# A change to a kernel

A Trainium2 kernel in raw Bass. Each change is traced through the code before it is run; then its result is given, and at the end why.

## The inputs

From the reference program:

~~~python
kernel_name = 'mk_vit_tower_d1_tok_img768_r4_2c705b'
~~~

The reference program's inputs, by name, type and shape:

~~~text
x: float32 [32, 3, 96, 96]
L0_tok_W1: float32 [768, 768]
L0_tok_b1: float32 [768]
L0_tok_W2: float32 [768, 192]
L0_tok_b2: float32 [192]
L0_attn_W_qkv: float32 [192, 4608]
L0_attn_b_qkv: float32 [4608]
L0_attn_W_proj: float32 [1536, 192]
L0_attn_b_proj: float32 [192]
L0_ffn_gate_weight: float32 [16, 192]
L0_ffn_Wg: float32 [16, 768, 192]
L0_ffn_Wu: float32 [16, 768, 192]
L0_ffn_Wd: float32 [16, 192, 768]
L0_ffn_Ws_g: float32 [384, 192]
L0_ffn_Ws_u: float32 [384, 192]
L0_ffn_Ws_d: float32 [192, 384]
~~~

## The kernel

This version passes the check below. Parts that the changes do not touch are left out, as marked.

~~~python
from contextlib import ExitStack
import concourse.bass as bass
import concourse.mybir as mybir
F32 = mybir.dt.float32
F32R = mybir.dt.float32r
BF16 = mybir.dt.bfloat16
U32 = mybir.dt.uint32
ACT = mybir.ActivationFunctionType
ALU = mybir.AluOpType
AX = mybir.AxisListType
IMAGES, SEQ, D = 32, 36, 192
N = IMAGES * SEQ
PATCH = 16
IN_DIM = 3 * PATCH * PATCH
HID = 768
HEADS = 8
QKV = HEADS * D
E, F_EXP, TOP_K, F_SH = 16, 768, 2, 384
CAP = N * TOP_K // E
EPS = 1e-5
G = 288
NG = N // G
T = 96
NT = G // T
KI = IN_DIM // 128
KH = HID // 128
DM, DR = 128, D - 128
PAIR = 72
BP = 4
NB = G // 9 // BP
BW = BP * PAIR
NQK = 24
HC = CAP // 2
KF = F_EXP // 128
KS = F_SH // 128
ROUNDS = CAP // 8
LN_LINKS = 13
QP = 2 * QKV + QKV
WC = 768
NQC = 2 * QKV // WC
XC = KI // 2
NA = N // 2
ds = bass.ds
def wait(eng, sem, value):
    if not isinstance(value, int) or value > 0:
        eng.wait_ge(sem, value)
class Chain:
    def __init__(self, eng, sem, start=0):
        self.eng, self.sem, self.n, self.off = eng, sem, start, 0
    def __call__(self, ins):
        self.n += 1
        ins.then_inc(self.sem, 1)
        self.eng.wait_ge(self.sem, self.off + self.n)
    def loop(self, turn, per):
        self.n, self.per, self.off = 0, per, turn * per
    def end(self):
        assert self.n == self.per, (self.n, self.per)
def in_parts(pe, out, x, w, start, stop, w_stationary=False):
    (xh, xl, xs), (wh, wl, whh, wrl) = x, w
    passes = [(xh, wh), (xl, wh), (xh, wl), (xs, whh), (xs[0:DR], wrl)]
    for n, (a, b) in enumerate(passes):
        a, b = (b, a) if w_stationary else (a, b)
        ins = pe.matmul(out, a, b, start=(start and n == 0), stop=(stop and n == len(passes) - 1))
    return ins
class Pick:
    def __init__(self, dve, scores, tops, topi, s_top):
        self.dve, self.scores, self.tops, self.topi, self.s_top, self.n = dve, scores, tops, topi, s_top, 0
    def steps(self, count):
        dve = self.dve
        for n in range(self.n, self.n + count):
            rs8 = slice(8 * (n // 3), 8 * (n // 3) + 8)
            if n % 3 == 0:
                ins = dve.max(self.tops[:, rs8], self.scores)
            elif n % 3 == 1:
                ins = dve.max_index(self.topi[:, rs8], self.tops[:, rs8], self.scores)
            else:
                ins = dve.match_replace(self.scores, self.tops[:, rs8], self.scores, -1.0)
            ins.then_inc(self.s_top, 1)
            dve.wait_ge(self.s_top, n + 1)
        self.n += count
# ... lines 81 to 101 left out
LN_LINKS = 6
OWNER = "AAAAAAAADADADADADADADADA" + "AD"
RING = len(OWNER)
RING_BANKS = [2, 3, 4, 5]
SCORE_BANKS = [2, 3, 0]
NSB = len(SCORE_BANKS)
PICKS_2 = [0, 0, 3, 3, 3, 3, 3, 6]
PICKS_3 = [3, 3, 3, 3, 3, 3, 3, 0]
AHEAD = 2
def owned(who, i):
    return OWNER[:i].count(who)
def vit_moe_kernel(nc, xT, W1, b1, W2, b2, Wqp, bqk, Wv, bv, bp, blocks, gateT, Wgu, Wd, Wsgu, Wsd, out):
    with ExitStack() as ctx:
        def sb(name, shape, dt=F32):
            return ctx.enter_context(nc.sbuf_tensor(name, shape, dt))
        def sem(name):
            return ctx.enter_context(nc.semaphore(name))
        out_rows = out.rearrange("a b c -> (a b) c")
        v_dram = nc.dram_tensor("v_scratch", [N, QKV], F32, kind="Internal").ap()
        x3_dram = nc.dram_tensor("x3_scratch", [N, D], F32, kind="Internal").ap()
# ... lines 122 to 134 left out
        B = [ctx.enter_context(nc.psum_tensor(f"bank{i}", [128, 512], F32)) for i in range(6)]
        ps67 = ctx.enter_context(nc.psum_tensor("bank67", [128, 1024], F32))
# ... lines 137 to 148 left out
        s_rexp = sem("s_rexp")
        s_sc = sem("s_sc")
        s_rone = sem("s_rone")
        s_topA = sem("s_topA")
# ... lines 153 to 159 left out
        def sb(name, shape, dt=F32):
            return attn.enter_context(nc.sbuf_tensor(name, shape, dt))
# ... lines 162 to 171 left out
        def logits(pe, out, ts):
            pe.matmul(out, gm[:, :], x3Tm[:, ts], start=True, stop=False)
            return pe.matmul(out, gr[:, :], x3Tr[:, ts], start=False, stop=True)
        def load_raw(sp, c):
            cs = ds(c * WC, WC)
            wait(sp, s_spm, c)
            sp.dma_start(raw[0][:, 0:WC], Wqp[0:DM, cs]).then_inc(s_rawm, 16)
            wait(sp, s_spr, c)
            sp.dma_start(raw[1][0:DR, 0:WC], Wqp[DM:D, cs]).then_inc(s_rawr, 16)
            sp.dma_start(raw[1][DR:128, 0:WC], Wqp[DM:D, cs]).then_inc(s_rawr, 16)
        def high_parts(act, c, parts, at):
            cs = ds(at * WC, WC)
            act.wait_ge(s_rawm, 16 * c + 16)
            act.activation(parts[0][:, cs], raw[0][:, 0:WC], ACT.Copy).then_inc(s_him, 1)
            act.wait_ge(s_rawr, 32 * c + 32)
            act.activation(parts[2][:, cs], raw[1][:, 0:WC], ACT.Copy).then_inc(s_hir, 1)
        def low_main(pool, c, parts, at):
            cs = ds(at * WC, WC)
            pool.wait_ge(s_him, c + 1)
            pool.tensor_tensor(parts[1][:, cs], raw[0][:, 0:WC], parts[0][:, cs].bitcast(F32),
                               ALU.subtract).then_inc(s_spm, 1)
        def low_rest(pool, c, parts, at):
            cs = ds(at * WC, WC)
            pool.wait_ge(s_hir, c + 1)
            pool.tensor_tensor(parts[3][:, cs], raw[1][0:DR, 0:WC], parts[2][0:DR, cs].bitcast(F32),
                               ALU.subtract).then_inc(s_spr, 1)
        with ExitStack() as st:
            def sb(name, shape, dt=F32):
                return st.enter_context(nc.sbuf_tensor(name, shape, dt))
            def sem(name):
                return st.enter_context(nc.semaphore(name))
# ... lines 203 to 253 left out
                def load_x(g):
                    sp.dma_start(xraw[:, :, :], xT[g]).then_inc(s_x, 16)
# ... lines 256 to 279 left out
                def stores(g):
                    for t in range(NT):
                        sp.wait_ge(s_vsb, g * 9 + 3 * t + 3)
                        sp.dma_start(v_dram[ds(g * G + t * T, T), :], vtok[0:T, t, :]).then_inc(s_vout[t], 16)
# ... lines 284 to 303 left out
                def copies(g):
                    pool.wait_ge(s_x2d, g * 2 + 2)
                    for o, i in ((x2h, x2gh), (x2l, x2gl), (x2s, x2gs)):
                        pool.tensor_copy(o[:, ds(g * G, G)], i[:, :]).then_inc(s_x2T, 1)
                def x_low(g):
                    for c in range(2):
                        ks = slice(c * XC, (c + 1) * XC)
                        pool.wait_ge(s_xh, 2 * g + c + 1)
                        pool.tensor_tensor(xl[:, ks, :], xraw[:, ks, :], xh[:, ks, :].bitcast(F32),
                                           ALU.subtract).then_inc(s_xl, 1)
# ... lines 314 to 324 left out
            def _(pe):
                def tok1(g):
                    for m in range(KH):
                        if isinstance(g, int) and g == 0:
                            pe.wait_ge(s_w1l, m + 1)
                        elif m == 0:
# ... lines 331 to 333 left out
                        for n, (w, x, k) in enumerate(parts):
                            if isinstance(g, int) and g == 0 and m == 0 and n % (3 * XC) == 0:
                                pe.wait_ge(s_xl0, k // XC + 1)
                            ins = pe.matmul(B[m % 2][:, 0:G], w[:, m, k, :], x[:, k, :],
                                            start=(n == 0), stop=(n == len(parts) - 1))
                        ins.then_inc(s_tok1, 1)
                def tok2(g):
                    pe.wait_ge(s_hT, g * KH + KH)
                    wait(pe, s_hsum, g)
                    for t in range(NT):
                        for k in range(KH):
                            ins = pe.matmul(tok_ps[:, t, :], hT[:, k, t * T:(t + 1) * T], w2[:, k, :],
                                            start=(k == 0), stop=(k == KH - 1))
                    ins.then_inc(s_tok2, 1)
# ... lines 348 to 382 left out
                def hidden(g, m):
                    act.wait_ge(s_tok1, g * KH + m + 1)
                    act.activation(hT[:, m, :], B[m % 2][:, 0:G], ACT.Relu, bias=b1s[:, m:m + 1]).then_inc(s_hT, 1)
                def root(g):
                    act.wait_ge(s_var, g + 1)
                    act.activation(std[:, :], ve[:, :], ACT.Sqrt).then_inc(s_std, 1)
                def turned(g):
                    act.wait_ge(s_x2ps, g + 1)
                    wait(act, s_x2T, g * 3)
                    act.activation(x2gh[:, :], B[2][:, 0:G], ACT.Copy).then_inc(s_x2a, 1)
                    act.activation(x2gs[0:DR, :], B[3][0:DR, 0:G], ACT.Copy).then_inc(s_x2a, 1)
                def x_high(g):
                    act.wait_ge(s_x, 16 * g + 16)
                    for c in range(2):
                        ks = slice(c * XC, (c + 1) * XC)
                        act.activation(xh[:, ks, :], xraw[:, ks, :], ACT.Copy).then_inc(s_xh, 1)
                def w1_high(m):
                    act.wait_ge(s_w1[m], 16)
                    act.activation(w1h[:, m, :, :], w1[:, m, :, :], ACT.Copy).then_inc(s_w1h, 1)
                def turn(g):
                    hidden(g + 1, 0)
                    root(g)
                    for m in range(1, KH):
                        hidden(g + 1, m)
                        if m == 3:
                            high_parts(act, g, qk_parts, g)
                    turned(g)
# ... lines 410 to 484 left out
        def items(g):
            return g * RING - 2 if not isinstance(g, int) or g > 0 else 0
        def sigmoid(dve, g, e):
            dve.wait_ge(s_rexp, g + 1)
            dve.tensor_scalar(e, e, 1.0, None, ALU.add).then_inc(s_rone, 1)
            dve.wait_ge(s_rone, g + 1)
            dve.reciprocal(e, e).then_inc(s_sc, 1)
        def close(dve, link, g):
            link.loop(g, LN_LINKS + 1)
            dve.wait_ge(s_proj, g + 1)
            if not isinstance(g, int) or g > 0:
                dve.wait_ge(s_qk, items(g) + RING)
                dve.wait_ge(s_x3out, g * NT * 16)
            dve.tensor_tensor(hsum[:, 0:2, :], B[1][0:T, 0:512].rearrange("p (t c) -> p t c", t=2)[:, :, 0:D],
                              bps[:, None, :].broadcast_to([T, 2, D]), ALU.add)
            dve.tensor_tensor(hsum[:, 2, :], proj_ps[2], bps[:, :], ALU.add).then_inc(s_hsum, 1)
            dve.wait_ge(s_hsum, g + 1)
            hg = h_all[:, ds(g * NT, NT), :]
            link(dve.tensor_tensor(hg, hg, hsum[:, :, :], ALU.add))
            layer_norm(dve, link, lambda t: h_all[:, ds(g * NT + t, 1), :].rearrange("p a d -> p (a d)"),
                       ln, g, s_var, s_std, s_xtok, spare)
            link.end()
        with ExitStack() as st:
            def sb(name, shape, dt=F32):
                return st.enter_context(nc.sbuf_tensor(name, shape, dt))
            def sem(name):
                return st.enter_context(nc.semaphore(name))
# ... lines 512 to 547 left out
            def evacuated(who, g, i):
                before = g * owned(who, RING) - 1 if not isinstance(g, int) or g > 0 else 0
                return before + owned(who, i)
            def bank(i):
                return B[RING_BANKS[i % 4]]
            @block.sync
            def _(sp):
                def load_v(g):
                    wait(sp, s_o, g * NB)
                    sp.dma_start(vp[:, :, :], v_dram[ds(g * G, G), :].rearrange(
                        "(n t) (j d) -> (t j) n d", t=9, j=HEADS)).then_inc(s_vin, 16)
                def store_x3(g):
                    sp.wait_ge(s_xtok, g * NT + NT)
                    for t in range(NT):
                        sp.dma_start(x3_dram[ds(g * G + t * T, T), :], xtok[:, t, :]).then_inc(s_x3out, 16)
# ... lines 563 to 569 left out
            def _(pe):
                def ring_free(g, i):
                    if i >= 4:
                        who = OWNER[i - 4]
                        pe.wait_ge(s_qka if who == "A" else s_qkd, evacuated(who, g, i - 3))
                def x3_turn(g, at):
                    pe.wait_ge(s_xtok, g * NT + NT)
                    ring_free(g + 1, at)
                    ring_free(g + 1, at + 1)
                    for t in range(NT):
                        ins = pe.transpose(bank(at)[:, t * T:(t + 1) * T], xtok[:, t, 0:DM], ident[0:T, 0:T])
                    ins.then_inc(s_qk, 1)
                    for t in range(NT):
                        ins = pe.transpose(bank(at + 1)[0:DR, t * T:(t + 1) * T], xtok[:, t, DM:D], ident[0:T, 0:T])
                    ins.then_inc(s_qk, 1)
                def scores(g, b):
                    if b >= NSB:
                        pe.wait_ge(s_sub, g * NB + b - NSB + 1)
                    for p in range(BP):
                        o = B[SCORE_BANKS[b % NSB]][0:PAIR, p * PAIR:(p + 1) * PAIR]
                        ts = slice((b * BP + p) * 9, (b * BP + p + 1) * 9)
                        pe.matmul(o, blkb[:, 0:PAIR], blkb[:, PAIR:2 * PAIR], start=True, stop=False)
                        pe.matmul(o, qm[:, ts, :].rearrange("p t j -> p (t j)"),
                                  km[:, ts, :].rearrange("p t j -> p (t j)"), start=False, stop=False)
                        ins = pe.matmul(o, qr[:, ts, :].rearrange("p t j -> p (t j)"),
                                        kr[:, ts, :].rearrange("p t j -> p (t j)"), start=False, stop=True)
                    ins.then_inc(s_e, 1)
                def turn_probs(g, b):
                    pe.wait_ge(s_prob, g * NB + b + 1)
                    if not isinstance(g, int) or g or b >= 2:
                        pe.wait_ge(s_atsb, g * NB + b - 1)
                    for p in range(BP):
                        ins = pe.transpose(B[4 + b % 2][0:PAIR, p * PAIR:(p + 1) * PAIR], pr[:, b % 4, p, :],
                                           ident[0:PAIR, 0:PAIR])
                    ins.then_inc(s_at, 1)
                def weigh(g, b):
                    pe.wait_ge(s_atsb, g * NB + b + 1)
                    if not isinstance(g, int) or g or b:
                        pe.wait_ge(s_ol, 2 * (g * NB + b))
                    for p in range(BP):
                        cs = slice(p * PAIR, (p + 1) * PAIR)
                        pe.matmul(B[6][:, cs], vp[:, b * BP + p, 0:DM], pt[:, b % 2, cs], start=True, stop=True)
                        ins = pe.matmul(B[7][0:DR, cs], vp[:, b * BP + p, DM:D], pt[:, b % 2, cs],
                                        start=True, stop=True)
                    ins.then_inc(s_o, 1)
                def project(g, t, batches, j0, j1):
                    pe.wait_ge(s_ol, 2 * (g * NB + batches))
                    ts = slice(t * T, (t + 1) * T)
                    for j in range(j0, j1):
                        cs = slice(j * D, (j + 1) * D)
                        ins = in_parts(pe, proj_ps[t], (oh[:, ts, j], ol[:, ts, j], os_[:, ts, j]),
                                       (ph[:, cs], pl[:, cs], phh[:, cs], prl[:, cs]), j == 0, j == HEADS - 1)
                    return ins
                def group(g):
                    first = isinstance(g, int)
                    for i in range(NQK):
                        ring_free(g, i)
                        cs, ts = slice(i * 128, (i + 1) * 128), ds(g * G, G)
                        in_parts(pe, bank(i)[:, 0:G], (x2h[:, ts], x2l[:, ts], x2s[:, ts]),
                                 (wh[:, cs], wl[:, cs], whh[:, cs], wrl[:, cs]), True, True, w_stationary=True).then_inc(s_qk, 1)
                    if not first:
                        x3_turn(g - 1, NQK)
                    last = NQK if first else RING
                    pe.wait_ge(s_qka, evacuated("A", g, last))
                    pe.wait_ge(s_qkd, evacuated("D", g, last))
                    pe.wait_ge(s_vin, g * 16 + 16)
                    for b in range(AHEAD):
                        scores(g, b)
                    for b in range(NB):
                        if b == 1 and not first:
                            pe.wait_ge(s_hsum, g)
                        if b + AHEAD < NB:
                            scores(g, b + AHEAD)
                        if b == 1 and not first:
                            logits(pe, B[1][:, 0:G], ds((g - 1) * G, G)).then_inc(s_rps, 1)
                        if b == NB - 2:
                            if first:
                                pe.wait_ge(s_spm, NQC + 2)
                                pe.wait_ge(s_spr, NQC + 2)
                            else:
                                pe.wait_ge(s_rexp, g)
                            project(g, 0, 3, 0, HEADS // 2)
                        if b == NB - 1:
                            project(g, 0, 3, HEADS // 2, HEADS)
                        turn_probs(g, b)
                        if b >= 1:
                            weigh(g, b - 1)
                    project(g, 1, 6, 0, HEADS // 2)
                    weigh(g, NB - 1)
                    project(g, 1, 6, HEADS // 2, HEADS)
                    project(g, 2, NB, 0, HEADS).then_inc(s_proj, 1)
                pe.wait_ge(s_watt, 5 * 16)
                pe.wait_ge(s_blk, 1)
                group(0)
                with pe.Fori(1, NG) as g:
                    group(g)
            def part(o, b):
                return o[:, b * 36:(b + 1) * 36, :].rearrange("p t j -> p (t j)")
            def ring_item(eng, g, i, evac):
                eng.wait_ge(s_qk, items(g) + i + 1)
                m, r = (qm, qr) if i < NQK // 2 else (km, kr)
                p, w = (i % 12) // 3, i % 3
                wait(eng, s_e, g * NB)
                if w < 2:
                    return evac(m[:, :, 2 * p + w], bank(i)[:, 0:G], bqks[:, i:i + 1])
                evac(r[:, :, 2 * p], bank(i)[0:DR, 0:G], bqks[0:DR, i:i + 1])
                return evac(r[:, :, 2 * p + 1], bank(i)[DR:128, 0:G], bqks[DR:128, i:i + 1])
            @block.scalar
            def _(act):
                def evac(o, i, bias):
                    return act.activation(o, i, ACT.Identity, bias=bias)
                def root(g):
                    act.wait_ge(s_var, g + 1)
                    act.activation(std[:, :], ve[:, :], ACT.Sqrt).then_inc(s_std, 1)
                def x3_main(g, at):
                    act.wait_ge(s_qk, items(g + 1) + at + 1)
                    act.activation(x3Tm[:, ds(g * G, G)], bank(at)[:, 0:G], ACT.Copy).then_inc(s_qka, 1)
                def exps(g, b):
                    act.wait_ge(s_sub, g * NB + b + 1)
                    act.activation(pr[:, b % 4, :, :], pr[:, b % 4, :, :], ACT.Exp).then_inc(s_exp, 1)
                def output(g, b):
                    act.wait_ge(s_o, g * NB + b + 1)
                    if not isinstance(g, int):
                        act.wait_ge(s_proj, g)
                    act.activation(part(oh, b), B[6][:, 0:BW], ACT.Copy).then_inc(s_oh, 1)
                    act.activation(part(os_, b)[0:DR], B[7][0:DR, 0:BW], ACT.Copy).then_inc(s_oh, 1)
                def group(g):
                    for i in range(NQK):
                        if OWNER[i] == "A":
                            ring_item(act, g, i, evac).then_inc(s_qka, 1)
                        if i == 3 and not isinstance(g, int):
                            root(g - 1)
                    if not isinstance(g, int):
                        x3_main(g - 1, NQK)
                    for b in range(AHEAD):
                        exps(g, b)
                    if isinstance(g, int):
                        high_parts(act, NQC, proj_parts, 0)
                    for b in range(NB):
                        act.wait_ge(s_at, g * NB + b + 1)
                        if not isinstance(g, int) or b >= 2:
                            act.wait_ge(s_o, g * NB + b - 1)
                        act.activation(pt[:, b % 2, :], B[4 + b % 2][0:PAIR, 0:BW], ACT.Copy,
                                       scale=float(D) ** -0.5).then_inc(s_atsb, 1)
                        if b + AHEAD < NB:
                            exps(g, b + AHEAD)
                        if b >= 1:
                            output(g, b - 1)
                        if b == 2 and isinstance(g, int):
                            high_parts(act, NQC + 1, proj_parts, 1)
                        if b == 1 and not isinstance(g, int):
                            act.wait_ge(s_rps, g)
                            act.activation(sel[:, ds((g - 1) * G, G)], B[1][0:E, 0:G], ACT.Exp,
                                           scale=-1.0).then_inc(s_rexp, 1)
                    output(g, NB - 1)
                group(0)
                with act.Fori(1, NG) as g:
                    group(g)
            @block.gpsimd
            def _(pool):
                def normalise(g, b):
                    pool.wait_ge(s_rec, g * NB + b + 1)
                    pool.tensor_tensor(pr[:, b % 4, :, :], pr[:, b % 4, :, :],
                                       ri[:, b % 4, :].unsqueeze(2).broadcast_to([PAIR, BP, PAIR]),
                                       ALU.mult).then_inc(s_prob, 1)
                lows = {1: (low_main, 0), 2: (low_rest, 0), 3: (low_main, 1), 4: (low_rest, 1)}
                for b in range(NB):
                    normalise(0, b)
                    if b in lows:
                        low, c = lows[b]
                        low(pool, NQC + c, proj_parts, c)
                with pool.Fori(1, NG) as g:
                    for b in range(NB):
                        normalise(g, b)
            @block.vector
            def _(dve):
                link = Chain(dve, s_dve)
                def evac(o, i, bias):
                    return dve.tensor_scalar(o, i, bias, None, ALU.add)
                def x3_rest(g, at):
                    dve.wait_ge(s_qk, items(g + 1) + at + 2)
                    dve.tensor_copy(x3Tr[:, ds(g * G, G)], bank(at + 1)[0:DR, 0:G]).then_inc(s_qkd, 1)
                def centre(g, b):
                    sc = B[SCORE_BANKS[b % NSB]][0:PAIR, 0:BW].rearrange("p (n k) -> p n k", n=BP)
                    dve.wait_ge(s_e, g * NB + b + 1)
                    dve.tensor_reduce(mx[:, b % 4, :], sc, AX.X, ALU.max).then_inc(s_max, 1)
                    dve.wait_ge(s_max, g * NB + b + 1)
                    if not isinstance(g, int) or g > 0 or b >= 4:
                        dve.wait_ge(s_at, g * NB + b - 3)
                    dve.tensor_tensor(pr[:, b % 4, :, :], sc,
                                      mx[:, b % 4, :].unsqueeze(2).broadcast_to([PAIR, BP, PAIR]),
                                      ALU.subtract).then_inc(s_sub, 1)
                def sums(g, b):
                    dve.wait_ge(s_exp, g * NB + b + 1)
                    dve.tensor_reduce(sm[:, b % 4, :], pr[:, b % 4, :, :], AX.X, ALU.add).then_inc(s_sum, 1)
                    dve.wait_ge(s_sum, g * NB + b + 1)
                    if not isinstance(g, int) or g > 0 or b >= 4:
                        dve.wait_ge(s_prob, g * NB + b - 3)
                    dve.reciprocal(ri[:, b % 4, :], sm[:, b % 4, :]).then_inc(s_rec, 1)
                def output_low(g, b):
                    dve.wait_ge(s_oh, 2 * (g * NB + b) + 1)
                    dve.tensor_tensor(part(ol, b), B[6][:, 0:BW], part(oh, b).bitcast(F32),
                                      ALU.subtract).then_inc(s_ol, 1)
                    dve.wait_ge(s_oh, 2 * (g * NB + b) + 2)
                    dve.tensor_tensor(part(os_, b)[DR:128], B[7][0:DR, 0:BW],
                                      part(os_, b)[0:DR].bitcast(F32), ALU.subtract).then_inc(s_ol, 1)
                def group(g, picks):
                    for i in range(NQK):
                        if OWNER[i] == "D":
                            ring_item(dve, g, i, evac).then_inc(s_qkd, 1)
                    if not isinstance(g, int) or g > 0:
                        x3_rest(g - 1, NQK)
                    for b in range(AHEAD):
                        centre(g, b)
                        sums(g, b)
                    for b in range(NB):
                        if b + AHEAD < NB:
                            centre(g, b + AHEAD)
                            sums(g, b + AHEAD)
                        if b >= 1:
                            output_low(g, b - 1)
                        if g and b == 1:
                            sigmoid(dve, g - 1, sel[:, (g - 1) * G:g * G])
                        if picks[b]:
                            dve.wait_ge(s_sc, 2)
                            first_picks.steps(picks[b])
                    output_low(g, NB - 1)
                dve.tensor_copy(blkb[:, :], blk[:, :]).then_inc(s_blk, 1)
                first_picks = Pick(dve, scA, topsA, topiA, s_topA)
                rounds = [[0] * NB, [0] * NB, PICKS_2, PICKS_3]
                for g in range(NG):
                    if g:
                        close(dve, link, g - 1)
                    group(g, rounds[g])
        attn.close()
        with ExitStack() as st:
            def sb(name, shape, dt=F32):
                return st.enter_context(nc.sbuf_tensor(name, shape, dt))
            def sem(name):
                return st.enter_context(nc.semaphore(name))
            wsm = sb("wsm", [DM, 2 * F_SH])
            wsr = sb("wsr", [DR, 2 * F_SH])
            wsd = sb("wsd", [128, KS, D])
            sgate = sb("sgate", [128, KS, G])
            sup = sb("sup", [128, KS, G])
            sa = sb("sa", [128, KS, G])
            ysh = sb("ysh", [T, NT, D])
            second = sb("second", [DR + E, NA + 2 * CAP])[DR:]
            scB, topsB, topiB = second[:, 0:NA], second[:, NA:NA + CAP], second[:, NA + CAP:].bitcast(U32)
            idA = sb("idA", [DR + E, CAP])[DR:]
            idB = sb("idB", [DR + E, CAP])[DR:]
            isB = sb("isB", [DR + E, CAP])[DR:]
            diff = sb("diff", [DR + E, CAP])[DR:]
            tops = sb("tops", [E, CAP])
            topf = sb("topf", [E, CAP])
            idx = sb("idx", [HC, 2, E], U32)
            scr = sb("scr", [HC, 2, E])
            idg = sb("idg", [HC, 2, 2], U32)
            ids = sb("ids", [HC, 2, 2], U32)
            wgm = [sb(f"wgm{u}", [DM, 2 * F_EXP]) for u in range(2)]
            wgr = [sb(f"wgr{u}", [DR, 2 * F_EXP]) for u in range(2)]
            wd = [sb(f"wd{u}", [128, KF, D]) for u in range(2)]
            xg = [sb(f"xg{u}", [HC, 2, D]) for u in range(2)]
            xgm = [sb(f"xgm{u}", [DM, CAP]) for u in range(2)]
            xgr = [sb(f"xgr{u}", [DR, CAP]) for u in range(2)]
            sl = sb("sl", [128, 2, 2, CAP])
            act32 = sb("act32", [128, 2, 2, CAP])
            ah = [sb(f"ah{u}", [128, KF, CAP], F32R) for u in range(2)]
            al = [sb(f"al{u}", [128, KF, CAP], F32R) for u in range(2)]
            wdh = [sb(f"wdh{u}", [128, KF, D], F32R) for u in range(2)]
            wdl = [sb(f"wdl{u}", [128, KF, D], F32R) for u in range(2)]
            ys = [sb(f"ys{u}", [HC, 2, D]) for u in range(2)]
            s_ws = sem("s_ws")
            s_x3ps = sem("s_x3ps")
            s_x3a = sem("s_x3a")
            s_x3d = sem("s_x3d")
            s_top = sem("s_top")
            s_topT = sem("s_topT")
            s_scB = sem("s_scB")
            s_pick = sem("s_pick")
            s_idx = sem("s_idx")
            s_sg = sem("s_sg")
            s_sga = sem("s_sga")
            s_sa = sem("s_sa")
            s_sd = sem("s_sd")
            s_sda = sem("s_sda")
            s_ysh = sem("s_ysh")
            s_init = sem("s_init")
            s_wgu = [sem(f"s_wgu{u}") for u in range(2)]
            s_wd = [sem(f"s_wd{u}") for u in range(2)]
            s_idg = sem("s_idg")
            s_ids = sem("s_ids")
            s_gath = [sem(f"s_gath{u}") for u in range(2)]
            s_xgt = sem("s_xgt")
            s_xga = sem("s_xga")
            s_xgd = sem("s_xgd")
            s_gu = sem("s_gu")
            s_silu = sem("s_silu")
            s_prod = sem("s_prod")
            s_ah = sem("s_ah")
            s_act = sem("s_act")
            s_wdh = sem("s_wdh")
            s_wdl = sem("s_wdl")
            s_y = sem("s_y")
            s_ys = sem("s_ys")
            s_scat = sem("s_scat")
            s_carry = sem("s_carry")
            block = st.enter_context(nc.Block())
            gu_banks = [(2, 3), (4, 5), (0, 1)]
            ysh_ps = [B[6][0:T, 0:D], B[6][0:T, 256:256 + D], B[7][0:T, 0:D]]
            ITEMS = KF // 2
            @block.sync
            def _(sp):
                sp.dma_start(wsm[:, :], Wsgu[0:DM, :]).then_inc(s_ws, 16)
                sp.dma_start(wsr[:, :], Wsgu[DM:D, :]).then_inc(s_ws, 16)
                sp.dma_start(wsd[:, :, :], Wsd).then_inc(s_ws, 16)
                def load_gu(e, u):
                    sp.dma_start(wgm[u][:, :], Wgu[ds(e, 1), 0:DM, :].rearrange("a p f -> (a p) f")).then_inc(s_wgu[u], 16)
                    sp.dma_start(wgr[u][:, :], Wgu[ds(e, 1), DM:D, :].rearrange("a p f -> (a p) f")).then_inc(s_wgu[u], 16)
                def load_d(e, u):
                    sp.dma_start(wd[u][:, :, :], Wd[ds(e, 1)].rearrange("a p k d -> (a p) k d")).then_inc(s_wd[u], 16)
                for e in range(2):
                    load_gu(e, e)
                    load_d(e, e)
                sp.wait_ge(s_xtok, NG * NT)
                for t in range(NT):
                    sp.dma_start(x3_dram[N - G + t * T:N - G + (t + 1) * T, :], xtok[:, t, :]).then_inc(s_x3out, 16)
                with sp.Fori(0, NG) as g:
                    sp.wait_ge(s_ysh, g + 1)
                    for t in range(NT):
                        sp.dma_start(out_rows[ds(g * G + t * T, T), :], ysh[:, t, :]).then_inc(s_init, 16)
                with sp.Fori(1, E // 2) as i:
                    for u in range(2):
                        e = 2 * i + u
                        sp.wait_ge(s_gu, (e - 2) * ITEMS + ITEMS)
                        load_gu(e, u)
                        sp.wait_ge(s_wdl, e - 1)
                        load_d(e, u)
            @block.tensor
            def _(pe):
                def gate_up_sh(g, m):
                    xm, xr = x3Tm[:, ds(g * G, G)], x3Tr[:, ds(g * G, G)]
                    if not isinstance(g, int) or g > 0:
                        pe.wait_ge(s_sga, (g - 1) * KS + m + 1)
                    for w in range(2):
                        o = B[gu_banks[m][w]][:, 0:G]
                        fs = slice(w * F_SH + m * 128, w * F_SH + (m + 1) * 128)
                        pe.matmul(o, wsm[:, fs], xm, start=True, stop=False)
                        ins = pe.matmul(o, wsr[:, fs], xr, start=False, stop=True)
                    ins.then_inc(s_sg, 1)
                def down_sh(g):
                    pe.wait_ge(s_sa, g * KS + KS)
                    wait(pe, s_sda, g * NT)
                    for t in range(NT):
                        for k in range(KS):
                            ins = pe.matmul(ysh_ps[t], sa[:, k, t * T:(t + 1) * T], wsd[:, k, :],
                                            start=(k == 0), stop=(k == KS - 1))
                    ins.then_inc(s_sd, 1)
                pe.wait_ge(s_ws, 3 * 16)
                gate_up_sh(0, 0)
                pe.wait_ge(s_xtok, NG * NT)
                for t in range(NT):
                    pe.transpose(B[6][:, t * T:(t + 1) * T], xtok[:, t, 0:DM], ident[0:T, 0:T])
                for t in range(NT):
                    ins = pe.transpose(B[7][0:DR, t * T:(t + 1) * T], xtok[:, t, DM:D], ident[0:T, 0:T])
                ins.then_inc(s_x3ps, 1)
                gate_up_sh(0, 1)
                pe.wait_ge(s_x3a, 1)
                pe.wait_ge(s_x3d, 1)
                logits(pe, B[6][:, 0:G], slice(N - G, N)).then_inc(s_rps, 1)
                pe.wait_ge(s_hsum, NG)
                gate_up_sh(0, 2)
                gate_up_sh(1, 0)
                pe.wait_ge(s_rexp, NG)
                down_sh(0)
                gate_up_sh(1, 1)
                gate_up_sh(1, 2)
                with pe.Fori(1, NG - 1) as g:
                    gate_up_sh(g + 1, 0)
                    down_sh(g)
                    gate_up_sh(g + 1, 1)
                    gate_up_sh(g + 1, 2)
                down_sh(NG - 1)
                pe.wait_ge(s_sda, NG * NT)
                pe.wait_ge(s_pick, 6)
                for n in range(2):
                    for h in range(2):
                        src = (topf, tops)[n]
                        ins = pe.transpose(B[5][0:HC, (2 * n + h) * E:(2 * n + h + 1) * E],
                                           src[:, h * HC:(h + 1) * HC], ident[0:E, 0:E])
                ins.then_inc(s_topT, 1)
                pe.wait_ge(s_idx, 2)
                def turn_tokens(i, u):
                    e = 2 * i + u
                    pe.wait_ge(s_gath[u], 32 * i + 32)
                    wait(pe, s_xga, e)
                    wait(pe, s_xgd, e)
                    for h in range(2):
                        pe.transpose(B[5][:, h * HC:(h + 1) * HC], xg[u][:, h, 0:DM], ident[0:HC, 0:HC])
                        ins = pe.transpose(B[4][0:DR, h * HC:(h + 1) * HC], xg[u][:, h, DM:D],
                                           ident[0:HC, 0:HC])
                    ins.then_inc(s_xgt, 1)
                def gate_up(e, u, n):
                    r = (ITEMS * u + n) % 2
                    if not isinstance(e, int) or e * ITEMS + n >= 2:
                        pe.wait_ge(s_prod, e * ITEMS + n - 1)
                    for w in range(2):
                        for m in range(2):
                            o = B[2 * w + r][:, m * CAP:(m + 1) * CAP]
                            f = w * F_EXP + (2 * n + m) * 128
                            pe.matmul(o, wgm[u][:, f:f + 128], xgm[u][:, :], start=True, stop=False)
                            ins = pe.matmul(o, wgr[u][:, f:f + 128], xgr[u][:, :], start=False, stop=True)
                    ins.then_inc(s_gu, 1)
                def down(i, u):
                    e = 2 * i + u
                    pe.wait_ge(s_wdl, e + 1)
                    pe.wait_ge(s_act, e * ITEMS + ITEMS - 1)
                    if not isinstance(e, int) or e >= 2:
                        pe.wait_ge(s_ys, 2 * e - 2)
                    for h in range(2):
                        parts = [(a, w, k) for k in range(KF) for a, w in
                                 ((ah[u], wdh[u]), (ah[u], wdl[u]), (al[u], wdh[u]))]
                        for n, (a, w, k) in enumerate(parts):
                            if h == 0 and n == len(parts) * (ITEMS - 1) // ITEMS:
                                pe.wait_ge(s_act, e * ITEMS + ITEMS)
                            ins = pe.matmul(B[6 + u][0:HC, h * 256:h * 256 + D], a[:, k, h * HC:(h + 1) * HC],
                                            w[:, k, :], start=(n == 0), stop=(n == len(parts) - 1))
                    ins.then_inc(s_y, 1)
                def turn(i, u):
                    e = 2 * i + u
                    pe.wait_ge(s_xga, e + 1)
                    pe.wait_ge(s_xgd, e + 1)
                    pe.wait_ge(s_wgu[u], 32 * i + 32)
                    gate_up(e, u, 0)
                    if not isinstance(e, int) or e > 0:
                        down(*((i, 0) if u else (i - 1, 1)))
                    gate_up(e, u, 1)
                    if not isinstance(e, int) or e < E - 1:
                        turn_tokens(*((i + 1, 0) if u else (i, 1)))
                    gate_up(e, u, 2)
                turn_tokens(0, 0)
                turn(0, 0)
                turn(0, 1)
                with pe.Fori(1, E // 2 - 1) as i:
                    turn(i, 0)
                    turn(i, 1)
                turn(E // 2 - 1, 0)
                turn(E // 2 - 1, 1)
                down(E // 2 - 1, 1)
            @block.scalar
            def _(act):
                act.activation(scB[:, 0:G], sel[:, N // 2:N // 2 + G], ACT.Copy).then_inc(s_scB, 1)
                def item(g, m):
                    act.wait_ge(s_sg, g * KS + m + 1)
                    if not isinstance(g, int) or g > 0:
                        act.wait_ge(s_sa, (g - 1) * KS + m + 1)
                    act.activation(sgate[:, m, :], B[gu_banks[m][0]][:, 0:G], ACT.Silu)
                    act.activation(sup[:, m, :], B[gu_banks[m][1]][:, 0:G], ACT.Copy).then_inc(s_sga, 1)
                def output_sh(g):
                    act.wait_ge(s_sd, g + 1)
                    wait(act, s_init, g * NT * 16)
                    for t in range(NT):
                        act.activation(ysh[:, t, :], ysh_ps[t], ACT.Copy).then_inc(s_sda, 1)
                act.wait_ge(s_var, NG)
                act.activation(std[:, :], ve[:, :], ACT.Sqrt).then_inc(s_std, 1)
                item(0, 0)
                act.wait_ge(s_x3ps, 1)
                act.activation(x3Tm[:, N - G:N], B[6][:, 0:G], ACT.Copy).then_inc(s_x3a, 1)
                item(0, 1)
                act.wait_ge(s_rps, NG)
                act.activation(scB[:, G:2 * G], B[6][0:E, 0:G], ACT.Exp, scale=-1.0).then_inc(s_rexp, 1)
                item(0, 2)
                item(1, 0)
                output_sh(0)
                item(1, 1)
                item(1, 2)
                with act.Fori(1, NG - 1) as g:
                    item(g + 1, 0)
                    output_sh(g)
                    item(g + 1, 1)
                    item(g + 1, 2)
                output_sh(NG - 1)
                def tokens_main(e, u):
                    act.wait_ge(s_xgt, e + 1)
                    act.activation(xgm[u][:, :], B[5][:, 0:CAP], ACT.Copy).then_inc(s_xga, 1)
                def silu(e, u, n):
                    r = (ITEMS * u + n) % 2
                    act.wait_ge(s_gu, e * ITEMS + n + 1)
                    act.activation(sl[:, r, :, :], B[r][:, 0:2 * CAP].rearrange("p (m c) -> p m c", m=2),
                                   ACT.Silu).then_inc(s_silu, 1)
                def turn(i, u):
                    e = 2 * i + u
                    act.wait_ge(s_wd[u], 16 * i + 16)
                    if not isinstance(e, int) or e >= 2:
                        act.wait_ge(s_y, e - 1)
                    act.activation(wdh[u][:, :, :], wd[u][:, :, :], ACT.Copy).then_inc(s_wdh, 1)
                    silu(e, u, 0)
                    silu(e, u, 1)
                    if not isinstance(e, int) or e < E - 1:
                        tokens_main(e + 1, 1 - u)
                    silu(e, u, 2)
                tokens_main(0, 0)
                turn(0, 0)
                turn(0, 1)
                with act.Fori(1, E // 2 - 1) as i:
                    turn(i, 0)
                    turn(i, 1)
                turn(E // 2 - 1, 0)
                turn(E // 2 - 1, 1)
            @block.gpsimd
            def _(pool):
                def product(g, m):
                    pool.wait_ge(s_sga, g * KS + m + 1)
                    wait(pool, s_sd, g)
                    pool.tensor_tensor(sa[:, m, :], sgate[:, m, :], sup[:, m, :], ALU.mult).then_inc(s_sa, 1)
                def residual(g):
                    pool.wait_ge(s_sda, g * NT + NT)
                    pool.tensor_tensor(ysh[:, :, :], ysh[:, :, :], h_all[:, ds(g * NT, NT), :],
                                       ALU.add).then_inc(s_ysh, 1)
                for m in range(KS):
                    product(0, m)
                with pool.Fori(0, NG - 1) as g:
                    product(g + 1, 0)
                    residual(g)
                    product(g + 1, 1)
                    product(g + 1, 2)
                residual(NG - 1)
                pool.wait_ge(s_idx, 2)
                def carry_wait(n):
                    wait(pool, s_carry, n)
                    pool.tensor_tensor(pspare[:, 0:1], pspare[:, 1:2], pspare[:, 1:2], ALU.mult).then_inc(s_carry, 1)
                def gather(e, u, n):
                    if not isinstance(e, int) or e >= 2:
                        pool.wait_ge(s_xgt, e - 1)
                    pool.tensor_copy(idg[:, u, :], idx[:, :, ds(e, 1)].rearrange("p h a -> p (h a)")).then_inc(s_idg, 1)
                    pool.wait_ge(s_idg, e + 1)
                    carry_wait(n)
                    for h in range(2):
                        pool.indirect_dma_start(xg[u][:, h, :], None, x3_dram,
                                                bass.IndirectOffsetOnAxis(ap=idg[:, u, h:h + 1], axis=0)
                                                ).then_inc(s_gath[u], 16)
                def scatter(e, u, n):
                    pool.wait_ge(s_ys, 2 * e + 2)
                    wait(pool, s_scat, e * 32)
                    pool.tensor_copy(ids[:, u, :], idx[:, :, ds(e, 1)].rearrange("p h a -> p (h a)")).then_inc(s_ids, 1)
                    pool.wait_ge(s_ids, e + 1)
                    carry_wait(n)
                    for h in range(2):
                        pool.indirect_dma_start(out_rows, bass.IndirectOffsetOnAxis(ap=ids[:, u, h:h + 1], axis=0),
                                                ys[u][:, h, :], None, compute_op=ALU.add).then_inc(s_scat, 16)
                pool.wait_ge(s_x3out, 16 * NT * NG)
                gather(0, 0, 0)
                gather(1, 1, 1)
                gather(2, 0, 2)
                pool.wait_ge(s_init, NG * NT * 16)
                scatter(0, 0, 3)
                gather(3, 1, 4)
                with pool.Fori(1, E // 2 - 1) as i:
                    scatter(2 * i - 1, 1, 4 * i + 1)
                    gather(2 * i + 2, 0, 4 * i + 2)
                    scatter(2 * i, 0, 4 * i + 3)
                    gather(2 * i + 3, 1, 4 * i + 4)
                for e in range(E - 3, E):
                    scatter(e, e % 2, E + e)
                pool.wait_ge(s_scat, E * 32)
            @block.vector
            def _(dve):
                close(dve, Chain(dve, s_dve), NG - 1)
                dve.wait_ge(s_x3ps, 1)
                dve.tensor_copy(x3Tr[:, N - G:N], B[7][0:DR, 0:G]).then_inc(s_x3d, 1)
                sigmoid(dve, NG - 1, scB[:, G:2 * G])
                first_picks = Pick(dve, scA, topsA, topiA, s_topA)
                first_picks.n = sum(PICKS_2 + PICKS_3)
                first_picks.steps(3 * ROUNDS - first_picks.n)
                dve.wait_ge(s_scB, 1)
                Pick(dve, scB, topsB, topiB, s_top).steps(3 * ROUNDS)
                rev = slice(None, None, -1)
                dve.tensor_copy(idA, topiA)
                dve.tensor_copy(idB, topiB).then_inc(s_pick, 1)
                dve.tensor_tensor(isB, topsB[:, rev], topsA, ALU.is_gt).then_inc(s_pick, 1)
                dve.tensor_tensor(tops[:, :], topsA, topsB[:, rev], ALU.max).then_inc(s_pick, 1)
                dve.wait_ge(s_pick, 3)
                dve.scalar_tensor_tensor(diff, idB[:, rev], float(NA), idA, ALU.add, ALU.subtract).then_inc(s_pick, 1)
                dve.wait_ge(s_pick, 4)
                dve.tensor_tensor(diff, diff, isB, ALU.mult).then_inc(s_pick, 1)
                dve.wait_ge(s_pick, 5)
                dve.tensor_tensor(topf[:, :], diff, idA, ALU.add).then_inc(s_pick, 1)
                dve.wait_ge(s_topT, 1)
                dve.tensor_copy(idx[:, :, :], B[5][0:HC, 0:2 * E].rearrange("p (h e) -> p h e", h=2)).then_inc(s_idx, 1)
                dve.tensor_copy(scr[:, :, :], B[5][0:HC, 2 * E:4 * E].rearrange("p (h e) -> p h e", h=2)).then_inc(s_idx, 1)
                dve.wait_ge(s_idx, 2)
                def tokens_rest(e, u):
                    dve.wait_ge(s_xgt, e + 1)
                    dve.tensor_copy(xgr[u][:, :], B[4][0:DR, 0:CAP]).then_inc(s_xgd, 1)
                def product(e, u, n):
                    r = (ITEMS * u + n) % 2
                    dve.wait_ge(s_silu, e * ITEMS + n + 1)
                    dve.tensor_tensor(act32[:, r, :, :], B[2 + r][:, 0:2 * CAP].rearrange("p (m c) -> p m c", m=2),
                                      sl[:, r, :, :], ALU.mult).then_inc(s_prod, 1)
                    dve.wait_ge(s_prod, e * ITEMS + n + 1)
                    if n == 0 and (not isinstance(e, int) or e >= 2):
                        dve.wait_ge(s_y, e - 1)
                    high = ah[u][:, 2 * n:2 * n + 2, :]
                    dve.tensor_copy(high, act32[:, r, :, :]).then_inc(s_ah, 1)
                    dve.wait_ge(s_ah, e * ITEMS + n + 1)
                    dve.tensor_tensor(al[u][:, 2 * n:2 * n + 2, :], act32[:, r, :, :], high.bitcast(F32),
                                      ALU.subtract).then_inc(s_act, 1)
                def weighted(e, u):
                    dve.wait_ge(s_y, e + 1)
                    if not isinstance(e, int) or e >= 2:
                        dve.wait_ge(s_scat, 32 * (e - 1))
                    for h in range(2):
                        dve.tensor_scalar(ys[u][:, h, :], B[6 + u][0:HC, h * 256:h * 256 + D],
                                          scr[:, h, ds(e, 1)], None, ALU.mult).then_inc(s_ys, 1)
                def turn(i, u):
                    e = 2 * i + u
                    product(e, u, 0)
                    dve.wait_ge(s_wdh, e + 1)
                    dve.tensor_tensor(wdl[u][:, :, :], wd[u][:, :, :], wdh[u][:, :, :].bitcast(F32),
                                      ALU.subtract).then_inc(s_wdl, 1)
                    if not isinstance(e, int) or e > 0:
                        weighted(e - 1, 1 - u)
                    product(e, u, 1)
                    if not isinstance(e, int) or e < E - 1:
                        tokens_rest(e + 1, 1 - u)
                    product(e, u, 2)
                tokens_rest(0, 0)
                turn(0, 0)
                turn(0, 1)
                with dve.Fori(1, E // 2 - 1) as i:
                    turn(i, 0)
                    turn(i, 1)
                turn(E // 2 - 1, 0)
                turn(E // 2 - 1, 1)
                weighted(E - 1, 1)
def kernel(**inputs):
    import numpy as _np
    import concourse.bacc as _bacc
    from concourse import mybir as _mybir
    from concourse.bass_utils import run_bass_kernel_spmd as _run
    a = {k: _np.asarray(v) for k, v in inputs.items()}
    x = a["x"].reshape(IMAGES, 3, 6, PATCH, 6, PATCH).transpose(0, 2, 4, 1, 3, 5).reshape(NG, G, KI, 128)
    Wq, Wk, Wv = _np.split(a["L0_attn_W_qkv"], 3, axis=1)
    bq, bk, bv = _np.split(a["L0_attn_b_qkv"], 3)
    def tiles(w):
        w = w.reshape(-1, 4, 2, D)
        rest = w[:, :, :, DM:].reshape(-1, 4, 1, 128)
        return _np.concatenate([w[:, :, :, :DM], rest], axis=2).reshape(-1, 12, 128)
    rows = _np.arange(PAIR) < PAIR // 2
    blocks = _np.zeros((2, 2 * PAIR), _np.float32)
    blocks[0, :PAIR], blocks[1, :PAIR] = rows, ~rows
    blocks[0, PAIR:], blocks[1, PAIR:] = _np.where(~rows, -1e30, 0), _np.where(rows, -1e30, 0)
    arrays = {
        "xT": x.transpose(0, 3, 2, 1),
        "W1": a["L0_tok_W1"].reshape(KI, 128, KH, 128).transpose(2, 1, 0, 3),
        "b1": a["L0_tok_b1"].reshape(KH, 128).T,
        "W2": a["L0_tok_W2"].reshape(KH, 128, D).transpose(1, 0, 2),
        "b2": a["L0_tok_b2"],
        "Wqp": _np.concatenate([tiles(Wq).reshape(D, QKV), tiles(Wk).reshape(D, QKV),
                                a["L0_attn_W_proj"].reshape(HEADS, D, D).transpose(1, 0, 2).reshape(D, QKV)], axis=1),
        "bqk": _np.concatenate([tiles(bq), tiles(bk)], axis=1)[0].T,
        "Wv": Wv, "bv": bv,
        "bp": a["L0_attn_b_proj"],
        "blocks": blocks,
        "gateT": a["L0_ffn_gate_weight"].T,
        "Wgu": _np.concatenate([a["L0_ffn_Wg"].transpose(0, 2, 1), a["L0_ffn_Wu"].transpose(0, 2, 1)], axis=2),
        "Wd": a["L0_ffn_Wd"].transpose(0, 2, 1).reshape(E, KF, 128, D).transpose(0, 2, 1, 3),
        "Wsgu": _np.concatenate([a["L0_ffn_Ws_g"].T, a["L0_ffn_Ws_u"].T], axis=1),
        "Wsd": a["L0_ffn_Ws_d"].T.reshape(KS, 128, D).transpose(1, 0, 2),
    }
    nc = _bacc.Bacc("TRN2", target_bir_lowering=False, num_devices=1)
    feed, args = {}, []
    for name, v in arrays.items():
        v = _np.ascontiguousarray(v)
        feed[f"in_{name}"] = v
        args.append(nc.dram_tensor(f"in_{name}", v.shape, _mybir.dt.from_np(v.dtype), kind="ExternalInput").ap())
    args.append(nc.dram_tensor("out_0", (IMAGES, SEQ, D), _mybir.dt.float32, kind="ExternalOutput").ap())
    vit_moe_kernel(nc, *args)
    r = _run(nc, [feed], core_ids=[0])
    return r.results[0]["out_0"]
~~~

## The check

Each version is built for the chip and then run in the instruction-level simulator with its race detector on. The run must end, and the outputs must be finite and agree with the reference within bounds. A version can fail by a data race, a semaphore race, a deadlock, NaN or inf, wrong values, a read of memory that it has not written, or a refusal by the build. The simulator fills memory that was never written with NaN and refuses most reads of bytes that still belong to an earlier tile.

## Change 1, to the kernel above

~~~diff
--- before.py
+++ after.py
@@ -788,7 +788,7 @@
                             sums(g, b + AHEAD)
                         if b >= 1:
                             output_low(g, b - 1)
-                        if g and b == 1:
+                        if g and b == 2:
                             sigmoid(dve, g - 1, sel[:, (g - 1) * G:g * G])
                         if picks[b]:
                             dve.wait_ge(s_sc, 2)
@@ -1137,10 +1137,10 @@
                 close(dve, Chain(dve, s_dve), NG - 1)
                 dve.wait_ge(s_x3ps, 1)
                 dve.tensor_copy(x3Tr[:, N - G:N], B[7][0:DR, 0:G]).then_inc(s_x3d, 1)
-                sigmoid(dve, NG - 1, scB[:, G:2 * G])
                 first_picks = Pick(dve, scA, topsA, topiA, s_topA)
                 first_picks.n = sum(PICKS_2 + PICKS_3)
                 first_picks.steps(3 * ROUNDS - first_picks.n)
+                sigmoid(dve, NG - 1, scB[:, G:2 * G])
                 dve.wait_ge(s_scB, 1)
                 Pick(dve, scB, topsB, topiB, s_top).steps(3 * ROUNDS)
                 rev = slice(None, None, -1)
~~~

### Trace

1. The diff, hunk by hunk.
 - Hunk 1, VectorE `group(g, picks)`: the guard on `sigmoid(dve, g - 1, sel[:, (g - 1) * G:g * G])` goes from `b == 1` to `b == 2`. It touches `sel`, `s_rexp`, `s_rone`, `s_sc`.
 - Hunk 2, last VectorE block: `sigmoid(dve, NG - 1, scB[:, G:2 * G])` moves from before the remaining `first_picks.steps` to after them, directly before `dve.wait_ge(s_scB, 1)` and the picks on `scB`. It touches `scB`, `s_rexp`, `s_rone`, `s_sc`, and the neighbours `s_topA`, `s_top`.

2. Hunk 1, the wait. With g=1, `sigmoid(dve, 0, ...)` waits `s_rexp >= 1`. ScalarE raises it at its own b=1, after `output(g, 0)` and `act.wait_ge(s_rps, g)`. On VectorE at b=2, `output_low(g, 1)` comes first and waits for an `s_oh` count that ScalarE posts in `output(g, 1)`, later in its queue than that Exp. So `s_rexp` is already up when the moved sigmoid is reached. Can the later place hold up another engine? PE needs `pe.wait_ge(s_rexp, g)`, posted by ScalarE, not by VectorE. No printed line outside `sigmoid` and the picks uses `s_sc`. No cycle arises.

3. Hunk 1, the picks. Does a pick now run before its score? At g=1 all picks are 0. At g=2, `PICKS_2 = [0, 0, 3, ...]` starts at b=2. In program order at b=2 the sigmoid on group 1 is issued first, making `s_sc` 2; then `dve.wait_ge(s_sc, 2)`; then three steps. The wait covers exactly that reciprocal. At g=3 picks start at b=0 with `s_sc` already 2. The definition of `scA` is left out; from `NA = N // 2` = 576 and two groups of 288, it should be groups 0 and 1, so g=3's sigmoid, on columns 576 to 863, does not meet it.

4. Hunk 1, the last trip. At g=3 the reciprocal writes `sel[:, 576:864]`, which ScalarE copies in the next block into `scB[:, 0:G]`. After the b=2 sigmoid come three more picks at that same b, each followed by a wait on its own `s_topA` count, then further b trips, as there were after b=1. The copy stays in a later block. The one-trip delay takes away no wait on that path.

5. Hunk 2, the steps moved ahead. `sum(PICKS_2 + PICKS_3)` is 21 + 21 = 42; `3 * ROUNDS` is 54; 12 steps remain on `scA`. These need only groups 0 and 1, whose `s_sc >= 2` was met earlier. Nothing here needs group 3. `s_x3d` is still raised before the picks, so PE's logits, `s_rps` and ScalarE's Exp (`s_rexp` to 4) proceed without VectorE. No deadlock.

6. Hunk 2, what follows the sigmoid now. Its body ends with
 `dve.wait_ge(s_rone, g + 1)`
 `dve.reciprocal(e, e).then_inc(s_sc, 1)`
 The wait on `s_rone >= 4` covers the add into `scB[:, 288:576]`. The reciprocal writes the same bytes and takes `s_sc` to 4. Next come `dve.wait_ge(s_scB, 1)` and, from `Pick.steps` with n=0, `dve.max(self.tops[:, rs8], self.scores)`, whose `scores` is all of `scB[:, 0:576]`.
 Which wait stands between the reciprocal and the max? `s_scB` is raised by ScalarE's copy into `scB[:, 0:G]`, the other half, which says nothing about the reciprocal. No line waits for `s_sc >= 4`. The first `s_top` wait comes after the max.

7. Does the queue close it? Both instructions are on VectorE and issue in order, but the Trainium skill's VectorE page states that the pipeline drain does not make a same-engine read-after-write safe: a consumer issued with no semaphore has been measured reading the producer's last columns stale. A semaphore wait or an intervening VectorE op removes the effect there. Here there is no intervening op, since a semaphore wait is handled by the sequencer alone.
 In the old order the 12 `scA` steps lay between; each posted `s_topA` and was waited for, so the reciprocal was complete before `scB` was read. The move took those waits out from between writer and reader.

8. The remaining places. `match_replace` on `scB` comes after step waits. `sigmoid`'s in-place add is covered by `s_rexp >= 4`. No new operand, shape or allocation appears, so neither the build nor space is at issue.

9. Weighing. Hunk 1 holds. Hunk 2 leaves the read of `scB[:, G:2G]` by the first `dve.max` unordered with the reciprocal's write, on every schedule. The race detector should report this read-after-write in SBUF before any wrong value could be compared. Forecast: a data race on `scB`.

Verdict before the run: it fails with a data race (chance of passing: 5 in 100).

### Result

The version failed with a data race.

~~~text
RaceCondition: Single-core race (core 0)
READ(second) without proper synchronization with prior op WRITE(second) which is DVE instruction #513, but this READ is only synchronized with DVE instructions through #512.
Prior Instruction I-4812 : DVE Reciprocal wait:S[s_rone]>=4 out=[dt.float32@second_set+55584:[[864, 16], [1, 288]]] in=[dt.float32@second_set+55584:[[864, 16], [1, 288]]]  update:S[s_sc]++1
Current Instruction I-4814 : DVE Max wait:S[s_scB]>=1 out=[dt.float32@second_set+55872:[[864, 16], [1, 8]]] in=[dt.float32@second_set+55296:[[864, 16], [1, 576]]]  update:S[s_top]++1
~~~

## Trying a fix

Step 6 found it: the Reciprocal, DVE instruction #513 with wait s_rone>=4, writes 288 columns at second_set+55584, and the Max reads 576 columns from +55296, waiting only for s_scB>=1. VectorE is known complete only through #512. Hunk 2 removed the picks between; a wait for s_sc>=4 must replace them.

~~~diff
--- before.py
+++ after.py
@@ -1142,4 +1142,5 @@
                 first_picks.steps(3 * ROUNDS - first_picks.n)
                 sigmoid(dve, NG - 1, scB[:, G:2 * G])
+                dve.wait_ge(s_sc, NG)
                 dve.wait_ge(s_scB, 1)
                 Pick(dve, scB, topsB, topiB, s_top).steps(3 * ROUNDS)
~~~

Four sigmoids each raise s_sc once, so NG = 4 is reached exactly when the last reciprocal completes, and the Max then follows its write. The wait is on an earlier instruction of the same queue, so it cannot deadlock. The later sigmoid in hunk 1 keeps its waits. The remaining risk is a hidden ordering on sel or on the semaphore counts, or a wait that the build merges badly with s_scB; both look small. Chance of passing: 90 in 100.

The patched version passed the check.

The run confirms that waiting for `s_sc` to reach `NG`, 4, before the first pick on `scB` clears the report and brings no deadlock or wrong value; the patched version was not run on a chip. The patch cures the fault: it waits for the reciprocal's own increment. It keeps both hunks and gives up only the issue of that `dve.max` before the reciprocal has completed. Hunk 1 was not tested alone.

## Why change 1 failed

The rule that decides the case is on the Trainium skill's VectorE page: queue order and the pipeline drain do not make a same-engine read-after-write safe; a completion wait does.

Before the change the 12 remaining `first_picks` steps lay between writer and reader. Each was issued after the reciprocal, posted `s_topA` and was waited for.

Stale reads were measured on trn2 where the reader took the tail just written. Here the max has 288 older columns to read as well, so whether this pair goes stale on a chip is not settled; not run.

The trace in hindsight. The forecast was right. Step 6 decided it, by asking which wait stands between the reciprocal and the max and finding that `s_scB` speaks for the other half; step 7 rightly refused queue order as a closure. Step 5's recount holds: 21 + 21 = 42 picks done, 54 in all, 12 left. Step 3's placing of `scA` rested on a left-out definition. The patched version keeps the later sigmoid of hunk 1 and passed, which supports steps 2 to 4 in the simulator. No second fault showed.

To carry over. When a block of instructions is moved from between a VectorE write and a VectorE read of the same bytes, list the waits that go with it, and check that an explicit drain remains between the two, or that some remaining wait before the read counts, directly or through another engine that waited for it, that writer's own increment or that of a later compute instruction from its queue (a nop's increment does not do).
